# A change to a kernel

A Trainium2 kernel in raw Bass. Each change is traced through the code before it is run; then its result is given, and at the end why.

## The inputs

The reference program's inputs, by name, type and shape:

~~~text
dense_ctx: float32 [512, 16]
ids: int32 [512, 39]
tbl_0: float32 [12500, 16]
tbl_1: float32 [125000, 16]
tbl_2: float32 [1250, 16]
tbl_3: float32 [1250, 16]
tbl_4: float32 [125000, 16]
tbl_5: float32 [125000, 16]
tbl_6: float32 [1000, 16]
tbl_7: float32 [125000, 16]
tbl_8: float32 [1000, 16]
tbl_9: float32 [1000, 16]
tbl_10: float32 [1000, 16]
tbl_11: float32 [1250, 16]
tbl_12: float32 [1250, 16]
tbl_13: float32 [125000, 16]
tbl_14: float32 [1000, 16]
tbl_15: float32 [12500, 16]
tbl_16: float32 [1000, 16]
tbl_17: float32 [1000, 16]
tbl_18: float32 [125000, 16]
tbl_19: float32 [1250, 16]
tbl_20: float32 [125000, 16]
tbl_21: float32 [1250, 16]
tbl_22: float32 [1250, 16]
tbl_23: float32 [12500, 16]
tbl_24: float32 [1000, 16]
tbl_25: float32 [12500, 16]
tbl_26: float32 [12500, 16]
tbl_27: float32 [1000, 16]
tbl_28: float32 [125000, 16]
tbl_29: float32 [1000, 16]
tbl_30: float32 [1250, 16]
tbl_31: float32 [12500, 16]
tbl_32: float32 [1250, 16]
tbl_33: float32 [125000, 16]
tbl_34: float32 [125000, 16]
tbl_35: float32 [1000, 16]
tbl_36: float32 [1250, 16]
tbl_37: float32 [125000, 16]
tbl_38: float32 [12500, 16]
W_top1: float32 [400, 512]
b_top1: float32 [512]
W_top2: float32 [512, 256]
b_top2: float32 [256]
W_top3: float32 [256, 1]
L0_rec_f0: float32 [1521, 128]
L0_rec_f1: float32 [4992, 128]
L0_rec_f2: float32 [4992, 128]
~~~

## The kernel

This version passes the check below. Lines that stand in the diff are not repeated here, as marked.

~~~python
from contextlib import ExitStack
import numpy as np
import concourse.bass as bass
from concourse import mybir
F32 = mybir.dt.float32
F32R = mybir.dt.float32r
I32 = mybir.dt.int32
ALU = mybir.AluOpType
ACT = mybir.ActivationFunctionType
P = 128
B, F, D, M = 512, 39, 16, 128
CHUNKS = B // P
TPG = 4
# ... lines 14 to 20 stand in the diff
FPB = 4
BLOCKS = -(-F // FPB)
NF = [min(FPB, F - FPB * j) for j in range(BLOCKS)]
PAIRS = TPG // 2
UNITS = TPG * BLOCKS
FMAS = TPG * FPB * BLOCKS // 2
SCALED = TPG * BLOCKS // 2
ADDS = PAIRS * 2 * (BLOCKS // 2 + 1)
SLOTS = BLOCKS
SB8 = P // D
QS = P // SB8
FG = F + 1
# ... lines 33 to 38 stand in the diff
    g = (f + k) % F
    return (f * F + g).reshape(-1), (g * F + f).reshape(-1)
def build(nc, ids, tables, w0a_d, w0b_d, f1, f2, wt1_d, bt1_d, wt2_d, bt2_d, wt3_d, dense_t, out):
    ctx = ExitStack()
    with ctx:
        def sb(name, shape, dt=F32):
            return ctx.enter_context(nc.sbuf_tensor(name, shape, dt))
        def sem(name):
            return ctx.enter_context(nc.semaphore(name))
        w1h = sb("w1h", [P, F * M], F32R)
        w1l = sb("w1l", [P, F * M], F32R)
        w0h = sb("w0h", [P, KT * M], F32R)
        w0l = sb("w0l", [P, KT * M], F32R)
        w2 = sb("w2", [P, F, M])
        wt1 = sb("wt1", [P, ZT, H1])
        wtd = sb("wtd", [DENSE + 1, H1])
        wt2 = sb("wt2", [P, H1 // P, H2])
        bt2 = sb("bt2", [1, H2])
        wt3 = sb("wt3", [P, H2 // P])
        ident = sb("ident", [P, P])
# ... lines 59 to 79 stand in the diff
        gs = sb("gs", [P, FG, P])
        z3t = sb("z3t", [P, P])
        dense_sb = sb("dense_sb", [DENSE + 1, B])
        h1s = sb("h1s", [P, H1])
        h2s = sb("h2s", [P, H2])
        y_sb = sb("y_sb", [1, B])
        w1_raw = gs[:].rearrange("p f b -> p (f b)")[:, 0:F * M]
# ... lines 87 to 93 stand in the diff
        e_dram = nc.dram_tensor("e_dram", [P, D, FG], F32, kind="Internal").ap()
# ... lines 95 to 104 stand in the diff
        x1_hi, x1_lo, z1_added = sem("x1_hi"), sem("x1_lo"), sem("z1_added")
        y_ready = sem("y_ready")
        fma_done = sem("fma_done")
        act_scaled = sem("act_scaled")
        pool_added = sem("pool_added")
        x2_ready, x2_stored, x2q_in = sem("x2_ready"), sem("x2_stored"), sem("x2q_in")
        ep_ready, ep_stored, eblk_in = sem("ep_ready"), sem("ep_stored"), sem("eblk_in")
        g_done, g_kept, z3_done, z3_ready = sem("g_done"), sem("g_kept"), sem("z3_done"), sem("z3_ready")
        z1_fold, dense_in = sem("z1_fold"), sem("dense_in")
        h1_done, h1_ready, h2_done, h2_ready = sem("h1_done"), sem("h1_ready"), sem("h2_done"), sem("h2_ready")
        y_done, y_kept, y_out = sem("y_done"), sem("y_kept"), sem("y_out")
        block = ctx.enter_context(nc.Block())
        @block.sync
        def _(sp):
            sp.dma_start(idx_all[:], ids.rearrange("(c p) f -> p c f", p=P)).then_inc(ids_in, 16)
            sp.dma_start(w0_a, w0a_d).then_inc(w0_in, 16)
            sp.dma_start(w0_b, w0b_d).then_inc(w0_in, 16)
            sp.dma_start(w1_raw.rearrange("p (f m) -> p f m", m=M),
                         f1.rearrange("(f g) m -> g f m", g=M)).then_inc(w1_in, 16)
            sp.dma_start(w2[:], f2.rearrange("(f g) m -> g f m", g=M)).then_inc(w2_in, 16)
            sp.dma_start(wt1[:], wt1_d[0:ZT * P, :].rearrange("(k p) n -> p k n", p=P)).then_inc(top_in, 16)
            sp.dma_start(wtd[0:DENSE, :], wt1_d[ZT * P:ZT * P + DENSE, :]).then_inc(top_in, 16)
            sp.dma_start(wtd[DENSE:DENSE + 1, :], bt1_d).then_inc(top_in, 16)
            sp.dma_start(wt2[:], wt2_d.rearrange("(k p) n -> p k n", p=P)).then_inc(top_in, 16)
            sp.dma_start(bt2[:], bt2_d).then_inc(top_in, 16)
# ... lines 130 to 135 stand in the diff
                             xd[:, gi % 2]).then_inc(x2_stored, 16)
            def load_x2q(c):
                sp.wait_ge(x2_stored, 64 * (c + 1))
                for s in range(SB8):
# ... lines 140 to 162 stand in the diff
            chunk(CHUNKS - 1, False, True)
            store_x2(CHUNKS - 1, 3)
            load_x2q(CHUNKS - 1)
            sp.wait_ge(y_kept, CHUNKS)
            sp.dma_start(out, y_sb[:]).then_inc(y_out, 16)
            sp.wait_ge(y_out, 16)
        @block.gpsimd
        def _(pool):
            nc.gpsimd.memset(ident[:], 0.0).then_inc(ident_zero, 1)
            pool.wait_ge(ident_zero, 1)
            nc.gpsimd.affine_select(out=ident[:], in_=ident[:], compare_op=ALU.not_equal, fill=1.0, base=0,
                                    pattern=[[-1, P]], channel_multiplier=1).then_inc(ident_ok, 1)
            def gather(f):
                nc.gpsimd.indirect_dma_start(
                    out=e_next[:, f, :], out_offset=None, in_=tables[f],
                    in_offset=bass.IndirectOffsetOnAxis(ap=idx_cur[:, f:f + 1], axis=0)).then_inc(gathered, 16)
            pool.wait_ge(ids_in, 16)
            nc.gpsimd.tensor_copy(idx_cur[:], idx_all[:, 0, :]).then_inc(idx_ok, 1)
# ... lines 181 to 229 stand in the diff
            chunk(0, True, False)
            with pool.Fori(1, CHUNKS - 1) as c:
                chunk(c, False, False)
            chunk(CHUNKS - 1, False, True)
        @block.scalar
        def _(act):
            act.wait_ge(w0_sum, 1)
# ... lines 237 to 248 stand in the diff
                    act.wait_ge(y_ready, UNITS * (G - 1))
                nc.scalar.copy(x1h[:, par, :], l1_ps[:]).then_inc(x1_hi, 1)
            def scale(G, gi, s, tt, first):
                p, j = s // 5, 2 * (s % 5) + 1
# ... lines 253 to 307 stand in the diff
            nc.vector.memset(ones_row[:], 1.0).then_inc(filled, 1)
            nc.vector.memset(dense_sb[:], 1.0).then_inc(filled, 1)
            nc.vector.memset(ep[:], 1.0).then_inc(filled, 1)
            nc.vector.memset(eblk[:], 0.0).then_inc(filled, 1)
            dve.wait_ge(w0_in, 32)
            nc.vector.tensor_tensor(w0_s, w0_a, w0_b, ALU.add).then_inc(w0_sum, 1)
            dve.wait_ge(w0h_ok, 1)
            nc.vector.tensor_tensor(w0l[0:ROWS[0], :], w0_s, w0h[0:ROWS[0], :].bitcast(F32),
# ... lines 316 to 338 stand in the diff
                nc.vector.tensor_tensor(x1l[:, gi % 2, :], l1_ps[:], x1h[:, gi % 2, :].bitcast(F32),
                                        ALU.subtract).then_inc(x1_lo, 1)
                if gi == 0:
                    nc.vector.tensor_copy(z1acc[:], l1_ps[:]).then_inc(z1_added, 1)
                else:
                    dve.wait_ge(z1_added, G)
                    nc.vector.tensor_tensor(z1acc[:], l1_ps[:], z1acc[:], ALU.add).then_inc(z1_added, 1)
            def fma(G, gi, s, i, tt, first):
                p, j = s // 5, 2 * (s % 5)
                tile, f = 2 * p + tt, FPB * j + i
# ... lines 349 to 355 stand in the diff
                    nc.vector.tensor_scalar(acc, y, e_col, None, ALU.mult).then_inc(fma_done, 1)
                else:
                    dve.wait_ge(fma_done, FMAS * G + n - 1)
                    nc.vector.scalar_tensor_tensor(out=acc, in0=y, scalar=e_col, in1=acc, op0=ALU.mult,
                                                   op1=ALU.add).then_inc(fma_done, 1)
            def join_x2(G, par):
                dve.wait_ge(fma_done, FMAS * (G + 1))
                dve.wait_ge(pool_added, ADDS * (G + 1))
                nc.vector.tensor_tensor(xd[:, par], xd[:, par], xp[:, par], ALU.add).then_inc(x2_ready, 1)
            def fold_z1(c, first):
# ... lines 366 to 375 stand in the diff
                nc.vector.tensor_scalar(h1s[:], l3_ps[:], 0.0, None, ALU.max).then_inc(h1_ready, 1)
            def relu_h2(c):
                dve.wait_ge(h2_done, c + 1)
                nc.vector.tensor_scalar(h2s[:], l3_ps[:, 0:H2], 0.0, None, ALU.max).then_inc(h2_ready, 1)
            def keep_y(c):
# ... lines 381 to 428 stand in the diff
            chunk(0, True, False)
            with dve.Fori(1, CHUNKS - 1) as c:
                chunk(c, False, False)
            chunk(CHUNKS - 1, False, True)
            end = CHUNKS - 1
            join_x2(4 * end + 3, 1)
            relu_h1(end)
            relu_h2(end)
# ... lines 437 to 450 stand in the diff
                w = slice(t * M, (t + 1) * M)
                nc.tensor.matmul(l1_ps[:], w0h[0:r, w], ph[0:r, slot, :], start=(t == 0), stop=False)
                nc.tensor.matmul(l1_ps[:], w0h[0:r, w], pl[0:r, slot, :], start=False, stop=False)
                nc.tensor.matmul(l1_ps[:], w0l[0:r, w], ph[0:r, slot, :], start=False,
                                 stop=(t == KT - 1)).then_inc(l1_done, 1)
            def layer2(G, gi, u, first):
                p, j, tt = u // 20, (u % 20) // 2, u % 2
                if not (first and gi == 0 and u < 4):
                    if j % 2 == 0:
                        pe.wait_ge(fma_done, FMAS * G + FMAS // 2 * p + 4 * j - 1 + tt)
                    else:
                        pe.wait_ge(act_scaled, SCALED * G + 10 * p + j - 2 + tt)
                cols = slice((2 * p + tt) * P, (2 * p + tt + 1) * P)
                rows = slice(FPB * j * M, (FPB * j + NF[j]) * M)
                y = l2_ps[:, u % 4, 0:NF[j] * M]
                xh, xl = x1h[:, gi % 2, cols], x1l[:, gi % 2, cols]
# ... lines 467 to 479 stand in the diff
                    pe.wait_ge(g_kept, QS * (c + 1))
                mm = nc.tensor.matmul(l3_ps[:, 0:P], w2[:, f, :], gs[:, f, :], start=(f == 0), stop=(f == F - 1))
                if f == F - 1:
                    mm.then_inc(z3_done, 1)
            def mlp1(c, m):
                if m == 0:
                    pe.wait_ge(z3_ready, c + 1)
                    pe.wait_ge(z1_fold, 2 * (c + 1))
                cols = slice(m * P, (m + 1) * P)
                for k, z in enumerate((z1t[:], gs[:, F, :], z3t[:])):
                    nc.tensor.matmul(l3_ps[:, cols], wt1[:, k, cols], z, start=(k == 0), stop=False)
                mm = nc.tensor.matmul(l3_ps[:, cols], wtd[:, cols], dense_sb[:, bass.ds(c * P, P)], start=False, stop=True)
                if m == H1 // P - 1:
                    mm.then_inc(h1_done, 1)
            def mlp2(c, m):
                if m == 0:
                    pe.wait_ge(h1_ready, c + 1)
                cols = slice(m * P, (m + 1) * P)
                for k in range(H1 // P):
                    nc.tensor.matmul(l3_ps[:, cols], wt2[:, k, cols], h1s[:, k * P:(k + 1) * P],
                                     start=(k == 0), stop=False)
                mm = nc.tensor.matmul(l3_ps[:, cols], bt2[:, cols], ones_row[:], start=False, stop=True)
                if m == H2 // P - 1:
                    mm.then_inc(h2_done, 1)
            def mlp3(c):
                pe.wait_ge(h2_ready, c + 1)
                for k in range(H2 // P):
                    mm = nc.tensor.matmul(l3_ps[0:1, 0:P], wt3[:, k:k + 1], h2s[:, k * P:(k + 1) * P],
                                          start=(k == 0), stop=(k == H2 // P - 1))
                mm.then_inc(y_done, 1)
# ... lines 510 to 550 stand in the diff
            with pe.Fori(1, CHUNKS - 1) as c:
                chunk(c, False, False)
# ... lines 553 to 559 stand in the diff
                mlp1(end, m)
            for m in range(H2 // P):
                mlp2(end, m)
            mlp3(end)
def kernel(**inputs):
    import concourse.bacc as _bacc
    from concourse.bass_utils import run_bass_kernel_spmd as _run
    f0 = np.asarray(inputs["L0_rec_f0"])
    a, b = pair_rows()
    w0 = np.zeros((2, KT * KPT * F, M), f0.dtype)
    w0[0, :a.size] = f0[a]
    w0[1, F:b.size] = f0[b[F:]]
    w0 = np.ascontiguousarray(w0.reshape(2, KT, KPT * F, M).transpose(0, 2, 1, 3)).reshape(2, KPT * F, KT * M)
    arrays = {"ids": np.ascontiguousarray(inputs["ids"])}
    for f in range(F):
        arrays[f"tbl_{f}"] = np.ascontiguousarray(inputs[f"tbl_{f}"])
    arrays["w0a"], arrays["w0b"] = np.ascontiguousarray(w0[0]), np.ascontiguousarray(w0[1])
    for name, key in (("f1", "L0_rec_f1"), ("f2", "L0_rec_f2"), ("wt1", "W_top1"), ("wt2", "W_top2")):
        arrays[name] = np.ascontiguousarray(inputs[key])
    arrays["wt3"] = np.ascontiguousarray(np.asarray(inputs["W_top3"]).reshape(H2 // P, P).T)
    arrays["bt1"] = np.ascontiguousarray(inputs["b_top1"]).reshape(1, H1)
    arrays["bt2"] = np.ascontiguousarray(inputs["b_top2"]).reshape(1, H2)
    arrays["dense_t"] = np.ascontiguousarray(np.asarray(inputs["dense_ctx"]).T)
    nc = _bacc.Bacc("TRN2", target_bir_lowering=False, num_devices=1)
    ap = {k: nc.dram_tensor(f"in_{k}", v.shape, mybir.dt.from_np(v.dtype), kind="ExternalInput").ap()
          for k, v in arrays.items()}
    out = nc.dram_tensor("out_y", (1, B), F32, kind="ExternalOutput").ap()
    build(nc, ap["ids"], [ap[f"tbl_{f}"] for f in range(F)], ap["w0a"], ap["w0b"], ap["f1"], ap["f2"],
          ap["wt1"], ap["bt1"], ap["wt2"], ap["bt2"], ap["wt3"], ap["dense_t"], out)
    r = _run(nc, [{f"in_{k}": v for k, v in arrays.items()}], core_ids=[0])
    return r.results[0]["out_y"].reshape(B, 1)
~~~

## The check

Each version is built for the chip and then run in the instruction-level simulator with its race detector on. The run must end, and the outputs must be finite and agree with the reference within bounds. A version can fail by a data race, a semaphore race, a deadlock, NaN or inf, wrong values, a read of memory that it has not written, or a refusal by the build. The simulator fills memory that was never written with NaN and refuses most reads of bytes that still belong to an earlier tile.

## Change 1, to the kernel above

~~~diff
--- before.py
+++ after.py
@@ -14,7 +14,6 @@
 GROUPS = D // TPG
 COLS = TPG * P
 NK = F // 2 + 1
-FX = F + NK - 1
 KPT = P // F
 KT = -(-NK // KPT)
 ROWS = [F * min(KPT, NK - KPT * t) for t in range(KT)]
@@ -33,6 +32,7 @@
 H1, H2 = 512, 256
 ZT = 3
 DENSE = 16
+G_SLOT, F_SLOT = 7, 15
 def pair_rows():
     k = np.arange(NK)[:, None]
     f = np.arange(F)[None, :]
@@ -59,21 +59,20 @@
         ones_row = sb("ones_row", [1, P])
         idx_all = sb("idx_all", [P, CHUNKS, F], I32)
         idx_cur = sb("idx_cur", [P, F], I32)
-        e_next = sb("e_next", [P, FX, D])
-        e_dve = sb("e_dve", [P, FX, D])
-        e_act = sb("e_act", [P, F, D])
+        e_next = sb("e_next", [P, F, D])
+        e_cur = sb("e_cur", [P, F, D])
         ep = sb("ep", [P, D, FG])
-        pairs = sb("pairs", [P, 2, TPG, KPT * F])
+        tripled = sb("tripled", [P, TPG, KPT, F])
+        turned = sb("turned", [KPT * F, COLS])
+        shifted = sb("shifted", [KPT * F, KT, COLS])
         ph = sb("ph", [P, 2, COLS], F32R)
         pl = sb("pl", [P, 2, COLS], F32R)
         x1h = sb("x1h", [P, 2, COLS], F32R)
         x1l = sb("x1l", [P, 2, COLS], F32R)
         scaled = sb("scaled", [P, BLOCKS, FPB * M])
-        lanes = sb("lanes", [P, 2, FPB * M])
         xd = sb("xd", [P, 2, TPG, M])
         xp = sb("xp", [P, 2, TPG, M])
         z1acc = sb("z1acc", [P, COLS])
-        z1half = sb("z1half", [P, COLS // 2])
         z1t = sb("z1t", [P, P])
         x2q = sb("x2q", [P, QS, M])
         eblk = sb("eblk", [P, QS, SB8 * FG])
@@ -87,7 +86,8 @@
         raw = scaled[:].rearrange("p s n -> p (s n)")
         w0_a, w0_b, w0_s = (raw[0:ROWS[0], n * KT * M:(n + 1) * KT * M] for n in range(3))
         l2_ps = ctx.enter_context(nc.psum_tensor("l2_ps", [P, 4, 512], F32))
-        t_ps = ctx.enter_context(nc.psum_tensor("t_ps", [P, 2, 512], F32))
+        turn_ps = ctx.enter_context(nc.psum_tensor("turn_ps", [P, 512], F32))
+        pair_ps = ctx.enter_context(nc.psum_tensor("pair_ps", [P, 512], F32))
         l1_ps = ctx.enter_context(nc.psum_tensor("l1_ps", [P, 512], F32))
         l3_ps = ctx.enter_context(nc.psum_tensor("l3_ps", [P, 512], F32))
         x2_dram = nc.dram_tensor("x2_dram", [P, D, M], F32, kind="Internal").ap()
@@ -95,10 +95,12 @@
         ids_in, w0_in, w1_in, w2_in, top_in = (sem(n) for n in ("ids_in", "w0_in", "w1_in", "w2_in", "top_in"))
         w0_sum, w0h_ok, w0l_ok, w1h_ok, w1l_ok = (sem(n) for n in ("w0_sum", "w0h_ok", "w0l_ok", "w1h_ok", "w1l_ok"))
         ident_zero, ident_ok, filled = sem("ident_zero"), sem("ident_ok"), sem("filled")
-        idx_ok, gathered, e_wrapped = sem("idx_ok"), sem("gathered"), sem("e_wrapped")
-        e_dve_ok, e_act_ok = sem("e_dve_ok"), sem("e_act_ok")
+        idx_ok, gathered, e_cur_ok = sem("idx_ok"), sem("gathered"), sem("e_cur_ok")
+        tripled_ok = sem("tripled_ok")
+        turned_ps = sem("turned_ps")
+        turned_ok = sem("turned_ok")
+        shifted_in = [sem(f"shifted_in{t}") for t in range(KT)]
         pairs_ok = sem("pairs_ok")
-        turned = sem("turned")
         pair_hi = sem("pair_hi")
         pair_lo = sem("pair_lo")
         l1_done = sem("l1_done")
@@ -130,6 +132,15 @@
             sp.dma_start(wt3[:], wt3_d).then_inc(top_in, 16)
             sp.wait_ge(filled, 4)
             sp.dma_start(dense_sb[0:DENSE, :], dense_t).then_inc(dense_in, 16)
+            def shift(G, first):
+                sp.wait_ge(turned_ok, G + 1)
+                for t in range(KT):
+                    if not first:
+                        sp.wait_ge(pairs_ok, KT * (G - 1) + t + 1)
+                    for j in range(ROWS[t] // F):
+                        k = KPT * t + j
+                        sp.dma_start(shifted[j * F:(j + 1) * F, t, :],
+                                     turned[k:k + F, :]).then_inc(shifted_in[t], 16)
             def store_x2(c, gi):
                 sp.wait_ge(x2_ready, 4 * c + gi + 1)
                 sp.dma_start(x2_dram[:, TPG * gi:TPG * gi + TPG, :],
@@ -140,23 +151,31 @@
                     sp.dma_start(x2q[s * D:(s + 1) * D, :, :],
                                  x2_dram.rearrange("(q s) d m -> s d q m", s=SB8)[s]).then_inc(x2q_in, 16)
             def chunk(c, first, last):
-                if not first:
-                    store_x2(c - 1, 3)
-                    load_x2q(c - 1)
-                    sp.wait_ge(x2q_in, 16 * SB8 * c)
-                store_x2(c, 0)
-                sp.wait_ge(ep_ready, c + 1)
-                if not first:
-                    sp.wait_ge(eblk_in, 16 * SB8 * c)
-                sp.dma_start(e_dram, ep[:]).then_inc(ep_stored, 16)
-                store_x2(c, 1)
-                sp.wait_ge(ep_stored, 16 * c + 16)
-                if not first:
-                    sp.wait_ge(z3_done, c)
-                for s in range(SB8):
-                    sp.dma_start(eblk[s * D:(s + 1) * D, :, s * FG:(s + 1) * FG],
-                                 e_dram.rearrange("(q s) d f -> s d q f", s=SB8)[s]).then_inc(eblk_in, 16)
-                store_x2(c, 2)
+                for gi in range(GROUPS):
+                    if not (last and gi == GROUPS - 1):
+                        shift(4 * c + gi + 1, False)
+                    if gi == 0 and not first:
+                        store_x2(c - 1, 3)
+                        load_x2q(c - 1)
+                    if gi == 1:
+                        if not first:
+                            sp.wait_ge(x2q_in, 16 * SB8 * c)
+                        store_x2(c, 0)
+                        sp.wait_ge(ep_ready, c + 1)
+                        if not first:
+                            sp.wait_ge(eblk_in, 16 * SB8 * c)
+                        sp.dma_start(e_dram, ep[:]).then_inc(ep_stored, 16)
+                    if gi == 2:
+                        store_x2(c, 1)
+                        sp.wait_ge(ep_stored, 16 * c + 16)
+                        if not first:
+                            sp.wait_ge(z3_done, c)
+                        for s in range(SB8):
+                            sp.dma_start(eblk[s * D:(s + 1) * D, :, s * FG:(s + 1) * FG],
+                                         e_dram.rearrange("(q s) d f -> s d q f", s=SB8)[s]).then_inc(eblk_in, 16)
+                    if gi == 3:
+                        store_x2(c, 2)
+            shift(0, True)
             chunk(0, True, False)
             with sp.Fori(1, CHUNKS - 1) as c:
                 chunk(c, False, False)
@@ -181,49 +200,43 @@
             pool.wait_ge(idx_ok, 1)
             for f in range(F):
                 gather(f)
-            def add(G, p, step, tt):
-                n = 2 * 6 * p + 2 * step + tt
-                tile = 2 * p + tt
-                acc, y = lanes[:, tt, :], scaled
+            def add(G, gi, p, step, tt):
+                n = 12 * p + 2 * step + tt
                 if step < 4:
                     pool.wait_ge(act_scaled, SCALED * G + 10 * p + 2 * (step + 1) + tt + 1)
-                if isinstance(G, int) and G == 0 and n < 2:
-                    pass
-                elif step == 0:
+                if step > 0:
                     pool.wait_ge(pool_added, ADDS * G + n - 1)
-                else:
-                    pool.wait_ge(pool_added, ADDS * G + n - 1)
-                if step == 0:
-                    nc.gpsimd.tensor_tensor(acc, y[:, tt, :], y[:, 2 + tt, :], ALU.add).then_inc(pool_added, 1)
-                elif step < 4:
-                    w = NF[2 * step + 3] * M
-                    nc.gpsimd.tensor_tensor(acc[:, 0:w], acc[:, 0:w], y[:, 2 * (step + 1) + tt, 0:w],
+                s = [scaled[:, 2 * ja + tt, :] for ja in range(5)]
+                if step < 3:
+                    nc.gpsimd.tensor_tensor(s[step + 1], s[step], s[step + 1], ALU.add).then_inc(pool_added, 1)
+                elif step == 3:
+                    w = NF[-1 - BLOCKS % 2] * M
+                    nc.gpsimd.tensor_tensor(s[3][:, 0:w], s[3][:, 0:w], s[4][:, 0:w],
                                             ALU.add).then_inc(pool_added, 1)
                 elif step == 4:
-                    nc.gpsimd.tensor_tensor(acc[:, 0:2 * M], acc[:, 0:2 * M], acc[:, 2 * M:4 * M],
+                    nc.gpsimd.tensor_tensor(s[3][:, 0:2 * M], s[3][:, 0:2 * M], s[3][:, 2 * M:4 * M],
                                             ALU.add).then_inc(pool_added, 1)
                 else:
-                    return nc.gpsimd.tensor_tensor(xp[:, G_PAR[0], tile, :], acc[:, 0:M], acc[:, M:2 * M],
-                                                   ALU.add).then_inc(pool_added, 1)
-            G_PAR = [0]
+                    nc.gpsimd.tensor_tensor(xp[:, gi % 2, 2 * p + tt, :], s[3][:, 0:M], s[3][:, M:2 * M],
+                                            ALU.add).then_inc(pool_added, 1)
             def chunk(c, first, last):
                 if not last:
                     pool.wait_ge(gathered, 16 * F * (c + 1))
                     nc.gpsimd.tensor_copy(idx_cur[:], idx_all[:].rearrange("p c f -> p (c f)")
                                           [:, bass.ds((c + 1) * F, F)]).then_inc(idx_ok, 1)
                     pool.wait_ge(idx_ok, c + 2)
-                    pool.wait_ge(e_dve_ok, c + 1)
-                    pool.wait_ge(e_act_ok, c + 1)
+                    pool.wait_ge(e_cur_ok, c + 1)
+                    pool.wait_ge(ep_ready, c + 1)
+                    pool.wait_ge(tripled_ok, GROUPS * c + 2)
                 todo = [] if last else list(range(F))
                 for gi in range(GROUPS):
                     G = 4 * c + gi
-                    G_PAR[0] = gi % 2
                     for p in range(PAIRS):
                         for step in range(6):
                             if step == 5 and p == 0 and not (first and gi < 2):
                                 pool.wait_ge(x2_ready, G - 1)
-                            add(G, p, step, 0)
-                            add(G, p, step, 1)
+                            add(G, gi, p, step, 0)
+                            add(G, gi, p, step, 1)
                             for f in todo[:2 if step == 0 else 1]:
                                 gather(f)
                             del todo[:2 if step == 0 else 1]
@@ -237,12 +250,24 @@
             nc.scalar.copy(w0h[0:ROWS[0], :], w0_s).then_inc(w0h_ok, 1)
             act.wait_ge(w1_in, 16)
             nc.scalar.copy(w1h[:], w1_raw).then_inc(w1h_ok, 1)
-            def keep_pair_hi(n, t, slot, early):
-                act.wait_ge(turned, n + 1)
+            def triple(G, gi, e):
+                if not (isinstance(G, int) and G == 0):
+                    act.wait_ge(turned_ps, G)
+                base = e[:, TPG * gi:TPG * gi + TPG, 0:F]
+                rep = bass.AP(tensor=base.tensor, offset=base.offset,
+                              ap=[list(base.ap[0]), list(base.ap[1]), [0, KPT], list(base.ap[2])])
+                nc.scalar.copy(tripled[:], rep).then_inc(tripled_ok, 1)
+            def keep_turned(G):
+                act.wait_ge(turned_ps, G + 1)
+                if not (isinstance(G, int) and G == 0):
+                    act.wait_ge(pairs_ok, KT * G)
+                nc.scalar.copy(turned[:], turn_ps[0:KPT * F, :]).then_inc(turned_ok, 1)
+            def keep_pair_hi(n, t, slot, bank, early):
+                act.wait_ge(pairs_ok, n + 1)
                 if not early:
                     act.wait_ge(l1_done, n - 1)
                 r = ROWS[t]
-                nc.scalar.copy(ph[0:r, slot, :], t_ps[0:r, slot, :]).then_inc(pair_hi, 1)
+                nc.scalar.copy(ph[0:r, slot, :], bank[0:r, :]).then_inc(pair_hi, 1)
             def keep_x1_hi(G, par, early):
                 act.wait_ge(l1_done, KT * (G + 1))
                 if not early:
@@ -253,55 +278,67 @@
                 tile, ja = 2 * p + tt, j // 2
                 act.wait_ge(y_ready, UNITS * G + 4 * s + 2 + tt + 1)
                 if not (first and gi == 0 and p == 0):
-                    act.wait_ge(pool_added, ADDS * G + 12 * (p - 1) + 2 * max(0, ja - 1) + tt + 1)
+                    free = (0, 1, 2, 5, 3)[ja]
+                    act.wait_ge(pool_added, ADDS * G + 12 * (p - 1) + 2 * free + tt + 1)
                 for i in range(NF[j]):
                     last = nc.scalar.activation(scaled[:, 2 * ja + tt, i * M:(i + 1) * M],
                                                 l2_ps[:, 2 + tt, i * M:(i + 1) * M], ACT.Copy,
-                                                scale=e_act[:, FPB * j + i, TPG * gi + tile:TPG * gi + tile + 1])
+                                                scale=ep[:, TPG * gi + tile, FPB * j + i:FPB * j + i + 1])
                 last.then_inc(act_scaled, 1)
-            def keep_g(c, q):
+            def keep_g(c, q, bank):
                 act.wait_ge(g_done, QS * c + q + 1)
                 nc.scalar.copy(gs[:].rearrange("p f b -> p b f")[:, SB8 * q:SB8 * (q + 1), :],
-                               l3_ps[:, 0:SB8 * FG].rearrange("p (b f) -> p b f", f=FG)).then_inc(g_kept, 1)
+                               bank[:, 0:SB8 * FG].rearrange("p (b f) -> p b f", f=FG)).then_inc(g_kept, 1)
             def keep_z3(c):
                 act.wait_ge(z3_done, c + 1)
                 nc.scalar.copy(z3t[:], l3_ps[:, 0:P]).then_inc(z3_ready, 1)
+            e_turned = e_next[:].rearrange("p f d -> p d f")
+            act.wait_ge(gathered, 16 * F)
+            triple(0, 0, e_turned)
+            keep_turned(0)
+            triple(1, 1, e_turned)
             for t in range(KT):
-                keep_pair_hi(t, t, t % 2, t < 2)
+                keep_pair_hi(t, t, t % 2, l2_ps[:, t % 2, :], t < 2)
             keep_x1_hi(0, 0, True)
             def chunk(c, first, last):
-                act.wait_ge(gathered, 16 * F * (c + 1))
-                if not first:
+                if first:
+                    act.wait_ge(filled, 4)
+                else:
                     act.wait_ge(act_scaled, SCALED * GROUPS * c)
-                nc.scalar.copy(e_act[:], e_next[:, 0:F, :]).then_inc(e_act_ok, 1)
-                act.wait_ge(e_act_ok, c + 1)
+                    act.wait_ge(ep_stored, 16 * c)
+                nc.scalar.copy(ep[:, :, 0:F], e_next[:].rearrange("p f d -> p d f")).then_inc(ep_ready, 1)
+                act.wait_ge(ep_ready, c + 1)
                 for gi in range(GROUPS):
                     G = 4 * c + gi
                     ahead = not (last and gi == GROUPS - 1)
-                    if gi == 1:
-                        act.wait_ge(filled, 4)
-                        if not first:
-                            act.wait_ge(ep_stored, 16 * c)
-                        nc.scalar.copy(ep[:, :, 0:F], e_act[:].rearrange("p f d -> p d f")).then_inc(ep_ready, 1)
                     for s in range(SLOTS):
+                        if ahead and s == 0:
+                            keep_turned(G + 1)
                         if ahead and 1 <= s <= KT:
-                            keep_pair_hi(KT * (G + 1) + s - 1, s - 1, (KT * (gi + 1) + s - 1) % 2, False)
+                            keep_pair_hi(KT * (G + 1) + s - 1, s - 1, (KT * (gi + 1) + s - 1) % 2, pair_ps, False)
                         if ahead and s == KT + 1:
                             keep_x1_hi(G + 1, (gi + 1) % 2, first and gi == 0)
+                        q = 2 * (SLOTS * gi + s - G_SLOT)
+                        if not first and 0 <= q < QS:
+                            keep_g(c - 1, q, l3_ps)
                         scale(G, gi, s, 0, first)
-                        if gi == 1 and not first and s >= 2:
-                            keep_g(c - 1, 2 * (s - 2))
-                        if gi == 3 and not first and s == 1:
+                        scale(G, gi, s, 1, first)
+                        if not first and 0 <= q < QS:
+                            keep_g(c - 1, q + 1, l3_ps)
+                        if gi == 2 and not first and s == SLOTS - 1:
                             keep_z3(c - 1)
-                        scale(G, gi, s, 1, first)
-                        if gi == 1 and not first and s >= 2:
-                            keep_g(c - 1, 2 * (s - 2) + 1)
+                    if gi < 2:
+                        triple(G + 2, gi + 2, ep)
+                    elif not last:
+                        if gi == 2:
+                            act.wait_ge(gathered, 16 * F * (c + 2))
+                        triple(G + 2, gi - 2, e_turned)
             chunk(0, True, False)
             with act.Fori(1, CHUNKS - 1) as c:
                 chunk(c, False, False)
             chunk(CHUNKS - 1, False, True)
             for q in range(QS):
-                keep_g(CHUNKS - 1, q)
+                keep_g(CHUNKS - 1, q, l2_ps[:, q % 4, :])
             keep_z3(CHUNKS - 1)
         @block.vector
         def _(dve):
@@ -316,23 +353,15 @@
                                     ALU.subtract).then_inc(w0l_ok, 1)
             dve.wait_ge(w1h_ok, 1)
             nc.vector.tensor_tensor(w1l[:], w1_raw, w1h[:].bitcast(F32), ALU.subtract).then_inc(w1l_ok, 1)
-            def form_pairs(n, t, slot, gi, e, early):
-                if not early:
-                    dve.wait_ge(turned, n - 1)
-                nk = ROWS[t] // F
-                base = e[:]
-                d0 = TPG * gi
-                row = list(base.ap[0])
-                left = bass.AP(tensor=base.tensor, offset=d0, ap=[row, [1, TPG], [0, nk], [D, F]])
-                right = bass.AP(tensor=base.tensor, offset=d0 + KPT * t * D,
-                                ap=[row, [1, TPG], [D, nk], [D, F]])
-                nc.vector.tensor_tensor(
-                    pairs[:, slot, :, 0:ROWS[t]].rearrange("p t (k f) -> p t k f", f=F),
-                    left, right, ALU.mult).then_inc(pairs_ok, 1)
-            def keep_pair_lo(n, t, slot):
+            def form_pairs(n, t, G, bank):
+                dve.wait_ge(shifted_in[t], 16 * (ROWS[t] // F) * (G + 1))
+                r = ROWS[t]
+                nc.vector.tensor_tensor(bank[0:r, :], turn_ps[0:r, :], shifted[0:r, t, :],
+                                        ALU.mult).then_inc(pairs_ok, 1)
+            def keep_pair_lo(n, t, slot, bank):
                 dve.wait_ge(pair_hi, n + 1)
                 r = ROWS[t]
-                nc.vector.tensor_tensor(pl[0:r, slot, :], t_ps[0:r, slot, :], ph[0:r, slot, :].bitcast(F32),
+                nc.vector.tensor_tensor(pl[0:r, slot, :], bank[0:r, :], ph[0:r, slot, :].bitcast(F32),
                                         ALU.subtract).then_inc(pair_lo, 1)
             def keep_x1_lo(G, gi, first):
                 dve.wait_ge(x1_hi, G + 1)
@@ -349,7 +378,7 @@
                 n = FMAS // 2 * p + 8 * (s % 5) + 2 * i + tt
                 if i == 0:
                     dve.wait_ge(y_ready, UNITS * G + 4 * s + tt + 1)
-                e_col = e_dve[:, f, TPG * gi + tile:TPG * gi + tile + 1]
+                e_col = e_cur[:, f, TPG * gi + tile:TPG * gi + tile + 1]
                 y = l2_ps[:, tt, i * M:(i + 1) * M]
                 acc = xd[:, gi % 2, tile, :]
                 if f == 0:
@@ -366,10 +395,10 @@
                 dve.wait_ge(z1_added, GROUPS * (c + 1))
                 if not first:
                     dve.wait_ge(h1_done, c)
-                nc.vector.tensor_tensor(z1half[:], z1acc[:, 0:2 * P], z1acc[:, 2 * P:4 * P],
+                nc.vector.tensor_tensor(z1acc[:, 0:2 * P], z1acc[:, 0:2 * P], z1acc[:, 2 * P:4 * P],
                                         ALU.add).then_inc(z1_fold, 1)
                 dve.wait_ge(z1_fold, 2 * c + 1)
-                nc.vector.tensor_tensor(z1t[:], z1half[:, 0:P], z1half[:, P:2 * P], ALU.add).then_inc(z1_fold, 1)
+                nc.vector.tensor_tensor(z1t[:], z1acc[:, 0:P], z1acc[:, P:2 * P], ALU.add).then_inc(z1_fold, 1)
                 dve.wait_ge(z1_fold, 2 * c + 2)
             def relu_h1(c):
                 dve.wait_ge(h1_done, c + 1)
@@ -381,48 +410,41 @@
                 dve.wait_ge(y_done, c + 1)
                 nc.vector.tensor_scalar(y_sb[:, bass.ds(c * P, P)], l3_ps[0:1, 0:P], 1.0, None,
                                         ALU.mult).then_inc(y_kept, 1)
-            def wrap_e(c):
-                dve.wait_ge(gathered, 16 * F * (c + 1))
-                nc.vector.tensor_copy(e_next[:, F:FX, :], e_next[:, 0:FX - F, :]).then_inc(e_wrapped, 1)
-                dve.wait_ge(e_wrapped, c + 1)
-            wrap_e(0)
-            form_pairs(0, 0, 0, 0, e_next, True)
+            dve.wait_ge(turned_ps, 1)
+            form_pairs(0, 0, 0, l2_ps[:, 0, :])
             for t in range(KT):
                 if t + 1 < KT:
-                    form_pairs(t + 1, t + 1, (t + 1) % 2, 0, e_next, t + 1 < 2)
-                keep_pair_lo(t, t, t % 2)
+                    form_pairs(t + 1, t + 1, 0, l2_ps[:, (t + 1) % 2, :])
+                keep_pair_lo(t, t, t % 2, l2_ps[:, t % 2, :])
             keep_x1_lo(0, 0, True)
             def chunk(c, first, last):
+                dve.wait_ge(gathered, 16 * F * (c + 1))
                 if not first:
                     dve.wait_ge(fma_done, FMAS * GROUPS * c)
-                nc.vector.tensor_copy(e_dve[:], e_next[:]).then_inc(e_dve_ok, 1)
-                dve.wait_ge(e_dve_ok, c + 1)
+                nc.vector.tensor_copy(e_cur[:], e_next[:]).then_inc(e_cur_ok, 1)
+                dve.wait_ge(e_cur_ok, c + 1)
                 for gi in range(GROUPS):
                     G = 4 * c + gi
                     ahead = not (last and gi == GROUPS - 1)
-                    late = not first
-                    if gi == GROUPS - 1 and ahead:
-                        wrap_e(c + 1)
                     if not (first and gi < 2):
                         dve.wait_ge(x2_stored, 16 * (G - 1))
                     for s in range(SLOTS):
-                        if ahead and s < KT:
-                            form_pairs(KT * (G + 1) + s, s, (KT * (gi + 1) + s) % 2, (gi + 1) % GROUPS,
-                                       e_next if gi == GROUPS - 1 else e_dve, False)
-                        if ahead and s == KT + 1:
-                            keep_x1_lo(G + 1, (gi + 1) % GROUPS, first)
                         for i in range(FPB):
                             for tt in range(2):
                                 fma(G, gi, s, i, tt, first)
-                            if i == 1 and ahead and 1 <= s <= KT:
-                                keep_pair_lo(KT * (G + 1) + s - 1, s - 1, (KT * (gi + 1) + s - 1) % 2)
+                        if ahead and 1 <= s <= KT:
+                            keep_pair_lo(KT * (G + 1) + s - 1, s - 1, (KT * (gi + 1) + s - 1) % 2, pair_ps)
+                        if ahead and s < KT:
+                            form_pairs(KT * (G + 1) + s, s, G + 1, pair_ps)
+                        if ahead and s == KT + 1:
+                            keep_x1_lo(G + 1, (gi + 1) % GROUPS, first)
                         if s == 3 and not (first and gi == 0):
                             join_x2(G - 1, (gi - 1) % 2)
-                        if gi == 3 and s == 6:
-                            if late:
+                        if gi == 3 and s == 5:
+                            if not first:
                                 relu_h1(c - 1)
                             fold_z1(c, first)
-                        if gi == 3 and s == 8 and late:
+                        if gi == 3 and s == 8 and not first:
                             relu_h2(c - 1)
                 if not first:
                     keep_y(c - 1)
@@ -437,14 +459,14 @@
             keep_y(end)
         @block.tensor
         def _(pe):
-            def turn_pairs(n, t, slot, early):
-                pe.wait_ge(pairs_ok, n + 1)
-                if not early:
-                    pe.wait_ge(pair_lo, n - 1)
-                r = ROWS[t]
+            def turn(G):
+                pe.wait_ge(tripled_ok, G + 1)
+                if not (isinstance(G, int) and G == 0):
+                    pe.wait_ge(pairs_ok, KT * G)
                 for k in range(TPG):
-                    last = nc.tensor.transpose(t_ps[0:r, slot, k * P:(k + 1) * P], pairs[:, slot, k, 0:r], ident[:])
-                last.then_inc(turned, 1)
+                    last = nc.tensor.transpose(turn_ps[0:KPT * F, k * P:(k + 1) * P],
+                                               tripled[:, k].rearrange("p k f -> p (k f)"), ident[:])
+                last.then_inc(turned_ps, 1)
             def contract_pairs(n, t, slot):
                 pe.wait_ge(pair_lo, n + 1)
                 r = ROWS[t]
@@ -467,13 +489,13 @@
                 nc.tensor.matmul(y, xh, w1h[:, rows], start=True, stop=False)
                 nc.tensor.matmul(y, xh, w1l[:, rows], start=False, stop=False)
                 nc.tensor.matmul(y, xl, w1h[:, rows], start=False, stop=True).then_inc(y_ready, 1)
-            def layer3_g(c, q, one_bank=True):
+            def layer3_g(c, q, bank, free=True):
                 if q == 0:
                     pe.wait_ge(x2q_in, 16 * SB8 * (c + 1))
                     pe.wait_ge(eblk_in, 16 * SB8 * (c + 1))
-                else:
+                elif free:
                     pe.wait_ge(g_kept, QS * c + q)
-                nc.tensor.matmul(l3_ps[:, 0:SB8 * FG], x2q[:, q, :], eblk[:, q, :], start=True,
+                nc.tensor.matmul(bank[:, 0:SB8 * FG], x2q[:, q, :], eblk[:, q, :], start=True,
                                  stop=True).then_inc(g_done, 1)
             def layer3_f(c, f):
                 if f == 0:
@@ -510,41 +532,42 @@
             pe.wait_ge(ident_ok, 1)
             pe.wait_ge(w0h_ok, 1)
             pe.wait_ge(w0l_ok, 1)
-            turn_pairs(0, 0, 0, True)
+            turn(0)
             for t in range(KT):
-                if t + 1 < KT:
-                    turn_pairs(t + 1, t + 1, (t + 1) % 2, t + 1 < 2)
                 contract_pairs(t, t, t % 2)
             pe.wait_ge(w1l_ok, 1)
             pe.wait_ge(w2_in, 16)
             pe.wait_ge(top_in, 96)
             pe.wait_ge(filled, 4)
             pe.wait_ge(dense_in, 16)
+            def layer3_and_mlp(c, gi, s, v):
+                q = 2 * (SLOTS * gi + s - G_SLOT) + v // 2
+                if v % 2 and 0 <= q < QS:
+                    layer3_g(c, q, l3_ps)
+                f = 3 * (SLOTS * gi + s - F_SLOT) + (0, 1, F, 2)[v]
+                if 0 <= f < F:
+                    layer3_f(c, f)
+                if gi == 3 and v == 3 and s < H1 // P:
+                    mlp1(c, s)
+                if gi == 3 and v == 3 and 6 <= s < 6 + H2 // P:
+                    mlp2(c, s - 6)
             def chunk(c, first, last):
                 for gi in range(GROUPS):
                     G = 4 * c + gi
                     ahead = not (last and gi == GROUPS - 1)
                     pe.wait_ge(x1_lo, G + 1)
                     for s in range(SLOTS):
+                        if ahead and s == 0:
+                            turn(G + 1)
                         for v in range(4):
-                            u = 4 * s + v
-                            layer2(G, gi, u, first)
-                            if first:
-                                continue
-                            if gi == 1 and s >= 2 and v % 2 == 1:
-                                layer3_g(c - 1, 2 * (s - 2) + v // 2)
-                            if gi == 2 and u < F:
-                                layer3_f(c - 1, u)
-                            if gi == 3 and v == 3 and 2 <= s < 2 + H1 // P:
-                                mlp1(c - 1, s - 2)
-                            if gi == 3 and v == 3 and 7 <= s < 7 + H2 // P:
-                                mlp2(c - 1, s - 7)
-                        if ahead and 1 <= s <= KT:
-                            if s == 1:
-                                pe.wait_ge(z1_added, G + 1)
-                            contract_pairs(KT * (G + 1) + s - 1, s - 1, (KT * (gi + 1) + s - 1) % 2)
-                        if ahead and s < KT:
-                            turn_pairs(KT * (G + 1) + s, s, (KT * (gi + 1) + s) % 2, False)
+                            layer2(G, gi, 4 * s + v, first)
+                            if v == 1 and ahead and 2 <= s < 2 + KT:
+                                t = s - 2
+                                if t == 0:
+                                    pe.wait_ge(z1_added, G + 1)
+                                contract_pairs(KT * (G + 1) + t, t, (KT * (gi + 1) + t) % 2)
+                            if not first:
+                                layer3_and_mlp(c - 1, gi, s, v)
                 if not first:
                     mlp3(c - 1)
             chunk(0, True, False)
@@ -553,7 +576,9 @@
             chunk(CHUNKS - 1, False, True)
             end = CHUNKS - 1
             for q in range(QS):
-                layer3_g(end, q)
+                if q >= 4:
+                    pe.wait_ge(g_kept, QS * end + q - 3)
+                layer3_g(end, q, l2_ps[:, q % 4, :], False)
             for f in range(F):
                 layer3_f(end, f)
             for m in range(H1 // P):
~~~

### Trace

1. Hunks in order.
 - FX goes; `G_SLOT, F_SLOT = 7, 15` arrive.
 - SBUF: e_dve, e_act, pairs, lanes and z1half go; e_cur, tripled, turned and shifted come.
 - PSUM: t_ps (2 banks) becomes turn_ps and pair_ps.
 - Semaphores: e_cur_ok, tripled_ok, turned_ps, turned_ok, shifted_in[7].
 - SP: `shift`, and a chunk looped over gi.
 - Pool: adds run in place in scaled; new waits precede the gathers.
 - ACT: triple, keep_turned, keep_pair_hi on a passed bank, scale from ep, keep_g moved.
 - DVE: form_pairs writes PSUM, z1acc folds in place, fold and relu move.
 - PE: turn, contract moved, `layer3_and_mlp`, and a tail of g over four l2 banks.

2. Constants: F=39, NK=20, KPT=3, KT=7, ROWS is 117 six times then 78, COLS=512, SLOTS=10, UNITS=40, FMAS=80, SCALED=20, ADDS=24, QS=16. PSUM: l2 4 + turn 1 + pair 1 + l1 1 + l3 1 = 8 banks, which fits exactly.

3. SBUF bytes per partition. w1h, w1l, w2 59904; w0h, w0l 7168; wt1, wtd, wt2, bt2, wt3 13320; ident, ones_row 1024; idx 780; e_next, e_cur 4992; ep 2560; tripled 1872; turned 2048; shifted 14336; ph, pl, x1h, x1l 16384; scaled 20480; xd, xp 8192; z1acc, z1t 2560; x2q 8192; eblk 20480; gs 20480; z3t 512; dense_sb 2048; h1s, h2s 3072; y_sb 2048. The sum is 212452. The Trainium skill's SBUF page leaves about 208 KiB after the descriptor scratch. It fits by about 350 bytes, small padding aside.

4. Are the pair rows right? tripled repeats 39 columns three times, so turn_ps row j*39+f holds e[f]. `turned[k:k + F, :]` with k=3t+j at most 19 reaches row 58 of 117 and gives e[(f+k)%39]. Their product is the order of pair_rows. form_pairs has one PSUM input, one SBUF input and an fp32 PSUM output, which the skill's PSUM page allows to VectorE.

5. Can turned or shifted be overwritten early? keep_turned(G) waits `pairs_ok, KT * G`; each pair waited its full shifted_in count, so the DMAs that read turned have ended. shift(G) waits `KT * (G - 1) + t + 1`, the last reader of shifted[:, t]. Per t, the count `16 * (ROWS[t] // F) * (G + 1)` cannot mix groups, because the next group's DMAs follow that pair. Closed. turn(G+1) waits pairs_ok KT*(G+1), which covers the ACT read of turn_ps too, since the pairs needed turned_ok.

6. Does pair_ps collide? DVE writes pair n, ACT copies after `pairs_ok, n + 1`, DVE subtracts after `pair_hi, n + 1`, and only then comes form_pairs n+1 on the same engine queue. ACT has finished by then. The last pair is DVE read, then DVE write, on one engine; the skill's VectorE page says the next op does not start until the pipe empties, so the read precedes the write. No cross-engine overlap remains.

7. Are scaled slots reused safely? For p=1, ja=3 waits `12*0 + 2*5 + tt + 1`, the final step-5 read of s[3]; ja=4 waits step 3, its only read; ja=0,1,2 wait steps 0,1,2. For G+1 with p=0 the base 24(G+1)-12 is the previous p=1. Step 3 uses NF[-1]=3, 384 columns, which is what ACT wrote in s[4]. Closed.

8. e_next and ep: Pool waits e_cur_ok c+1, ep_ready c+1 and tripled_ok 4c+2 before gathering anew; these are the copies of e_next, and triples up to group 4c+1. ACT rewrites ep after ep_stored 16*c and act_scaled 80c; the ones column comes from the memset under filled 4. Closed.

9. Does chunk 0 advance? For G=0, s=0: PE turn(1) has tripled_ok 2 and pairs_ok 7 from the prologue. keep_turned(1) gives turned_ok 2, SP shifts, and form_pairs(1,0) runs. Pair t forms at s=t, is split at s=t+1 and contracted at PE s=t+2; ACT's x1_hi at s=8 needs contract t=6 at PE s=8, v=1, which needs only fma and pair_lo of s=7. No cycle. In chunk 0 `if not first` skips layer 3.

10. layer3_and_mlp, first for c=1 inside the Fori, called with chunk 0. q = 2*(10*gi+s-7)+v//2 on odd v: gi=0, s=7, v=1 gives 2*0+0=0; s=7, v=3 gives 1; gi=1, s=4 gives 14 and 15. ACT's keep_g sits at the same slots. So the first layer3_g is at s=7 and the last at gi=1, s=4.

11. f = 3*(10*gi+s-15) + (0, 1, F, 2)[v]. At gi=1, s=5 (offset 0): v=0 gives 0, v=1 gives 1, v=2 gives 39, v=3 gives 2. The 39 is rejected by `if 0 <= f < F`. At the end, offset 12: 36, 37, 75, 38. From offset 0 on, each f is issued once.

12. Is v=2 also rejected at negative offsets? At gi=0, s=0 the offset is -15, and 3*(-15)+39 = -6: rejected. At s=1, -42+39 = -3: rejected. At s=2, -39+39 = 0, and `0 <= 0 < 39` holds. So PE calls layer3_f(c-1, 0) at gi=0, s=2, v=2, thirteen slots before its intended place. Later negative offsets would likewise issue f=3, 6, up to 36.

13. What does that call do? Its f == 0 branch contains `pe.wait_ge(g_kept, QS * (c + 1))`; with argument c-1=0 the wait is g_kept >= 16. Only keep_g increments g_kept, and none has run: chunk 0 does no layer 3, and chunk 1's start at s=7. ACT's keep_g(0, 0) waits `g_done, QS * c + q + 1` = 1, and g_done comes only from PE's layer3_g, first issued at s=7, v=1, behind the blocked wait on PE's own queue.

14. Could another source free it? No other printed line increments g_kept, and the lines left out of layer3_f cannot remove a printed wait. PE stops with g_kept 0 in the first loop trip; ACT and DVE then stop on y_ready, and SP and Pool follow.

15. The remaining tail: layer3_g(end, q) uses bank q%4, and q>=4 waits g_kept 16*end+q-3, the copy of q-4. That is sound but never reached.

16. Weighing: nothing found in chunk 0 fails, and the space fits narrowly. The circular wait of steps 12 and 13 is certain on every schedule, so the forecast is a deadlock at chunk 1, group 0, slot 2, before any wrong accumulation in l3_ps can show.

Verdict before the run: it deadlocks (chance of passing: 4 in 100).

### Result

The version failed with a data race.

~~~text
RaceCondition: Single-core race (core 0)
WRITE(l2_ps) without proper synchronization with prior op READ(l2_ps) which is DVE instruction #10, but this WRITE is only synchronized with DVE instructions through #8.
Prior Instruction I-4353 : DVE TensorTensor wait:S[pair_hi]>=1 out=[dt.float32r@pl_set:[[1024, 117], [1, 512]]] in=[dt.float32@l2_ps_set:[[2048, 117], [1, 512]], dt.float32@ph_set:[[1024, 117], [1, 512]]] op=AluOpType.subtract  update:S[pair_lo]++1
Current Instruction I-4355 : DVE TensorTensor wait:S[shifted_in2]>=48 out=[dt.float32@l2_ps_set:[[2048, 117], [1, 512]]] in=[dt.float32@turn_ps_set:[[512, 117], [1, 512]], dt.float32@shifted_set+1024:[[3584, 117], [1, 512]]] op=AluOpType.mult  update:S[pairs_ok]++1
~~~

## Trying a fix

The prior op reads `l2_ps` and subtracts: `keep_pair_lo(0)`, DVE #10, updating `pair_lo`. The refused write, waiting `shifted_in2` >= 48, is `form_pairs(2)`, which reuses bank 0. Its wait covers DMAs, and `pair_hi` >= 1 had covered only pair 0's write, consistent with #8. Step 6 trusted queue order for this read-then-write; the change dropped the old formation wait, which had covered it through `turned` and `pair_lo`. Pair n needs `pair_lo` >= n - 1 over two banks, and >= n in the loop, where `pair_ps` is one bank with the same gap. Waiting before `form_pairs` on the consumer's own count covers exactly those reads. Steps 12 and 13 still hold: `F` at v = 2 admits `layer3_f` early, so v = 2 must be excluded.

~~~diff
--- before.py
+++ after.py
@@ -415,4 +415,6 @@
             for t in range(KT):
                 if t + 1 < KT:
+                    if t > 0:
+                        dve.wait_ge(pair_lo, t)
                     form_pairs(t + 1, t + 1, 0, l2_ps[:, (t + 1) % 2, :])
                 keep_pair_lo(t, t, t % 2, l2_ps[:, t % 2, :])
@@ -436,4 +438,5 @@
                             keep_pair_lo(KT * (G + 1) + s - 1, s - 1, (KT * (gi + 1) + s - 1) % 2, pair_ps)
                         if ahead and s < KT:
+                            dve.wait_ge(pair_lo, KT * (G + 1) + s)
                             form_pairs(KT * (G + 1) + s, s, G + 1, pair_ps)
                         if ahead and s == KT + 1:
@@ -546,5 +549,5 @@
                     layer3_g(c, q, l3_ps)
                 f = 3 * (SLOTS * gi + s - F_SLOT) + (0, 1, F, 2)[v]
-                if 0 <= f < F:
+                if v != 2 and 0 <= f < F:
                     layer3_f(c, f)
                 if gi == 3 and v == 3 and s < H1 // P:
~~~

Each awaited `pair_lo` count comes from subtractions already issued on DVE, and each of those needs only earlier pairs, so the new waits add no cycle. Excluding v = 2 leaves f = 0 to 38 once each, starting at group 1, slot 5, after the sixteen g products. No memory or semaphore is added. The remaining risk is a later race in the long layer 3 schedule or the tail, which the first stop hid; the recount of their waits found none. Chance of passing: 82 in 100.

The patched version passed the check.

The pass bears out the missing `pair_lo` order; it was not run on a chip. The waits cure the fault and give up only letting DVE issue a formation before the split that last reads its bank completes. The loop wait and `v != 2` were not tested alone. One correction: the old formation wait, `dve.wait_ge(turned, n - 1)`, guarded the SBUF tile `pairs`, not the PSUM bank.

## Why change 1 failed

Rule, from the message: for this race detector, a DVE compute instruction's write needs a wait or an explicit drain covering an earlier DVE compute instruction's read of the same bytes, though both are on the same engine. Before the change PE wrote t_ps, and `pe.wait_ge(pair_lo, n - 1)` in `turn_pairs`, removed here, guarded that bank.

Chip harm is unclear: the Trainium skill's VectorE page measures stale read-after-write despite the drain, and a write after a read is another case, which that measurement does not decide.

The trace in hindsight. Step 6 met the hazard in pair_ps and closed it with "the next op does not start until the pipe empties". The same VectorE page calls the drain no data-visibility fence and says an op that is not held starts earlier, so the page does not support that closure; no semaphore was looked for.

No step visited the prologue's use of l2_ps, where `l2_ps[:, (t + 1) % 2, :]` returns to bank 0 at pair 2. Listing each printed `pair_lo` wait would have shown that only PE's `contract_pairs` has one.

Step 16's "nothing found in chunk 0 fails" rests on this; the prologue comes before any chunk, so the race stopped the run ahead of the forecast deadlock.

Steps 12 and 13 stand by the printed code. The deadlock itself was not run; the patched version removes it with `v != 2`.

To carry over. When a change moves a buffer's writer onto the engine that also reads it, look for a wait or an explicit drain covering that last read before each reuse of the bank, prologue included; queue order on that engine does not satisfy this race detector.
